# A change to a kernel

A Trainium2 kernel in raw Bass. Each change is traced through the code before it is run; then its result is given, and at the end why.

## The inputs

From the reference program:

~~~python
kernel_name = 'mk_seq_preln_d2_jaxref_r8_c606b5'
~~~

The reference program's inputs, by name, type and shape:

~~~text
L0_attn_data: float32 [4, 256, 512]
L0_attn_weight: float32 [512, 512]
L0_attn_mask: int32 [512, 512]
L0_ffn_weight_int4: int8 [512, 256]
L0_ffn_weight_scale: float16 []
L0_ffn_bias: float16 [512]
L1_attn_codes_attn: int32 [4, 512, 512]
L1_attn_scales_attn: float32 [4, 512, 8]
L1_attn_codes_gu: int32 [2, 1792, 512]
L1_attn_scales_gu: float32 [2, 1792, 8]
L1_attn_codes_down: int32 [512, 1792]
L1_attn_scales_down: float32 [512, 28]
L1_attn_lora_A_h: float32 [6, 16, 512]
L1_attn_lora_A_down: float32 [16, 1792]
L1_attn_lora_B_attn: float32 [4, 512, 16]
L1_attn_lora_B_gu: float32 [2, 1792, 16]
L1_attn_lora_B_down: float32 [512, 16]
L1_ffn_w_gate: float32 [1376, 512]
L1_ffn_w_up: float32 [1376, 512]
L1_ffn_w_down: float32 [512, 1376]
L1_ffn_mlp_output_scale: float32 [512]
L1_ffn_lr_A: float32 [512, 64]
L1_ffn_lr_B: float32 [64, 512]
L1_ffn_up_reorder_index: int32 [512]
L1_ffn_down_reorder_index: int32 [1376]
~~~

## The kernel

This version passes the check below. Parts that the changes do not touch are left out, as marked.

~~~python
from contextlib import ExitStack
import itertools
import numpy as np
import concourse.bass as bass
from concourse import mybir
F32, F32R, F16 = mybir.dt.float32, mybir.dt.float32r, mybir.dt.float16
BF16 = mybir.dt.bfloat16
I8, I32, U32 = mybir.dt.int8, mybir.dt.int32, mybir.dt.uint32
ALU = mybir.AluOpType
ACT = mybir.ActivationFunctionType
AX, AXY = mybir.AxisListType.X, mybir.AxisListType.XY
P = 128
D = 512
T = 1024
NT = T // P
KD = D // P
HT = T // 2
FI = 1792
NG = FI // 256
FF = 1376
NFT = (FF + P - 1) // P
RANK = 16
FP4_BLOCK = 16
KEPT = 128
LR = 64
EPS = 1e-5
NF4_SHIFT = 4096.0
LEAST_LARGE = 1.5 * 2.0 ** 22
TIES_UP = 1.0 + 2.0 ** -22
NF4 = np.array([-1.0, -0.6961928009986877, -0.5250730514526367, -0.39491748809814453, -0.28444138169288635,
                -0.18477343022823334, -0.09105003625154495, 0.0, 0.07958029955625534, 0.16093020141124725,
                0.24611230194568634, 0.33791524171829224, 0.44070982933044434, 0.5626170039176941,
                0.7229568362236023, 1.0], np.float32)
HITS, FALLS, RISES = 0, 1, 2
LOOK_ORDER = (HITS, FALLS, RISES)
HIT_VALUE = RISES + 2
HIT_CODES = (0, 1, 14, 15)
PE_LOWS = 3
MASK_LOWS = 2
LOW_IN_TURNS = (2, 3, 6, 7)
LATER_SUMS = {("h", 0, 1): 6, ("h", 0, 2): 7, ("h", 1, 0): 4, ("h", 1, 1): 5}
MORE_HOTS = 24
ACT_FALLS = 20
def act_falls(t):
    return t >= ACT_FALLS
def parts_of(t, m):
    return 1 if act_falls(t) else PARTS[m]
def unshift(t):
    return ALONE_SHIFT if act_falls(t) else 1.0 / NF4_SHIFT
def split_done(ln, n):
    return ("act", "tlow", ln, n) if ln < PE_LOWS else ("dve", "tdiff", ln, n)
def hot_ring(t):
    return "hot" if t < MORE_HOTS else "hot8"
FALLING = ((6, 252 / 256, 0), (5, 17 / 256, 0), (4, 103 / 256, -7), (3, 299 / 512, -21))
RISING = ((8, 92 / 256, 105 / 256, 0), (9, 83 / 256, 103 / 256, 0), (10, 121 / 256, 252 / 256, -19),
          (12, 291 / 256, 797 / 256, -10))
PARTS = {HITS: 1, FALLS: 2, RISES: 2}
ALONE_SHIFT = 0.00036367875873111188
FALLING_ALONE = ((6, 131, 131, -1.9111328125), (5, 125, 186, -0.058807373046875), (4, 136, 427, -0.09381103515625),
                 (3, 25, 584, -0.0968017578125))
RISING_ALONE = ((8, 148, 152, 1.478515625), (9, 49, 121, -0.021392822265625), (10, 136, 341, 0.08880615234375),
                (12, 157, 430, 0.1925048828125))
PAIRED_WEIGHTS = 192
def two_factors(value):
    ones = 1.0 + np.arange(1024.0) / 1024.0
    others = np.float16(value / ones)
    i = np.argmin(np.abs(others.astype(np.float64) * ones - value))
    return ones[i], others[i]
def nf4_tables():
    codes = np.arange(16.0)
# ... lines 71 to 108 left out
    codes = np.arange(16.0)
# ... lines 110 to 130 left out
def constants():
    ident = np.eye(P, dtype=np.float32)
    groups = np.kron(np.eye(4, dtype=np.float32), np.ones((32, 32), np.float32))
    channel = np.arange(D, dtype=np.float32).reshape(KD, P).T.copy()
    levels, diag = nf4_tables()
    return {"c_ident": ident, "c_groups": groups, "c_channel": channel, "c_levels": levels, "c_diag": diag}
CU = 2
INT4_RATE = 0.6
EARLY_RATE = 1.4
ATT_RATE = 1.0
NF4_RATE = 0.86
MAX_RATE = 1.0
FP4_RATE = 0.8
CHUNKS = [(f, min(512, FF - f)) for f in range(0, FF, 512)]
PER = FF * D // P
GM_PARTS = [(c, min(2 * D, PER - c)) for c in range(0, PER, 2 * D)]
GM_ALL = [(name, i) for name in ("gate", "up", "down") for i in range(len(GM_PARTS))]
HN = NT // 2
AHEAD = tuple((NG - 1, n) for n in range(HN, HN + 3))
SCALED_AT = {(0, 0): (0, 1), (0, 2): (1, HN), (HN - 1, 0): (HN, NT)}
NB_X = (D - KEPT) // FP4_BLOCK
NB_H = FF // FP4_BLOCK
OUTER = {"gate": [4, 4, 3], "up": [4, 4, 3], "down": [KD] * 3}
STREAM = [(name, c) for name in ("gate", "up", "down") for c in range(len(CHUNKS))]
def row_tiles(c):
    f0, w = CHUNKS[c]
    return [(t, min(P, w - t * P)) for t in range((w + P - 1) // P)]
class Plan:
    def __init__(self):
        self.steps, self.nth, self.kinds = [], {}, {}
        self.rings, self.slot, self.freed = {}, {}, {}
        self.dma_sum, self.dma_at = {}, {}
    def note(self, kind, *key):
        self.kinds[kind] = self.kinds.get(kind, 0) + 1
        self.nth[(kind, *key)] = self.kinds[kind]
    def add(self, kind, *key):
        self.note(kind, *key)
        self.steps.append((kind, *key))
    def take(self, ring, size, key, *freed_by):
        users = self.rings.setdefault(ring, [])
        n = len(users)
        self.slot[(ring, key)] = n % size
        self.freed[(ring, key)] = users[n - size] if n >= size else ()
        users.append(freed_by)
    def inherit(self, ring, slots):
        self.rings[ring] = [next((u for i, u in reversed(list(enumerate(self.rings.get(old, [])))) if i % size == slot),
                                 ()) for old, size, slot in slots]
    def sends(self, name, key, n=1):
        self.dma_sum[name] = self.dma_sum.get(name, 0) + 16 * n
        self.dma_at[key] = (name, self.dma_sum[name])
class Side:
    def __init__(self, gen, rate=1.0):
        self.gen, self.rate, self.owed = gen, rate, 0.0
    def step(self):
        self.owed += self.rate
        while self.owed >= 1.0:
            self.owed -= 1.0
            next(self.gen, None)
def weave(main, *sides):
    for _ in main:
        for side in sides:
            side.step()
def drain(gen):
    for _ in gen:
        pass
def nf4_jobs():
    jobs, last_of = [], {}
# ... lines 198 to 201 left out
        jobs.append(dict(of=("attn", 3), k0=k0, lora="out", last=True, fresh=True, after=None))
    n_attn = len(jobs)
    def add_gate_up(g):
        for k0 in range(0, KD, CU):
            jobs.append(dict(of=("gu", g), k0=k0, lora=("gu", g), last=True, fresh=True,
                             after=("gu", g - 2, 1) if g >= 2 else ("block", 1 + g)))
        last_of["gu", g] = len(jobs) - 1
    def add_down(g):
        jobs.append(dict(of=("down", g), k0=2 * (g % 2), lora=("down", g), last=True, fresh=True,
                         after=("d", g - 2, 1) if g >= 2 else ("merged",)))
        last_of["down", g] = len(jobs) - 1
# ... lines 213 to 219 left out
    sides = {}
    for side in ("left", "right"):
# ... lines 222 to 237 left out
        for n, it in enumerate(items):
            it["n"] = n
        sides[side] = items
    return sides
def make_plan():
    p = Plan()
    jobs, n_attn, last_of = nf4_jobs()
    p.jobs, p.n_attn, p.last_of = jobs, n_attn, last_of
    through, made, unsettled, halved = {None}, [0], [], []
    p.turns = 0
    def turn_bank(key, *freed_by):
        p.take("turn", 2, key, *freed_by)
        p.turns += 1
    def fetch(i):
        p.add("fetch", i)
        p.sends("raw_in", ("raw", i))
    def cast(i):
        p.add("cast", i)
    def ship(i):
        p.add("ship", i)
        p.sends("codes_out", ("codes", i))
    def spread(t):
        if t < CU * len(jobs):
            p.add("spread", t)
            p.sends(f"rep_in{t % 2}", ("rep", t))
    def scales(t):
        if t < CU * len(jobs):
            p.add("scales", t)
            p.sends(f"sc_in{t % 3}", ("sc", t), 1 if jobs[t // CU]["lora"] == "qkv" else 2)
    sides, rests = lora_items(jobs), []
    p.sides = sides
    def lora_load(side, n):
        if n < len(sides[side]):
            p.add("lora_load", side, n)
            p.sends(f"lora_{side}", ("lora", side, n), 2 if sides[side][n]["name"][0] == "qkv" else 3)
    def stacks(i):
        for side, items in sides.items():
            for n, it in enumerate(items):
                if it["split"] == i:
                    p.add("stack", side, n)
                    rests.append((side, n))
    def stack_rests():
        while rests:
            side, n = rests.pop(0)
            p.add("rest", side, n)
            lora_load(side, n + 1)
    def hits(t):
        if t == MORE_HOTS:
            assert ("merge_mm", KD - 1) in p.nth
            p.inherit("hot8", [("hot", 6, i) for i in range(6)])
            p.rings["hot8"] += [(("pe", "merge_mm", KD - 1),)] * 2
        for m in LOOK_ORDER:
            p.add("ramp" if m == RISES or m == FALLS and act_falls(t) else "hit", t, m)
            p.take(hot_ring(t), 6 if t < MORE_HOTS else 8, (t, m), ("pe", "spent", t, m))
    def look(t):
        p.add("look", t)
        for m in LOOK_ORDER:
            p.note("spent", t, m)
    def lora(t):
        if jobs[t // 2]["last"]:
            p.add("lora", t)
            p.note("made", t)
            unsettled.append(t)
    def assemble(t):
        j = jobs[t // 2]
        p.add("assemble", t)
        p.note("scaled", t)
        if not j["fresh"]:
            p.note("merged", t)
            if not j["last"]:
                p.take("q_out", 2, ("z", t), ("dve", "merged", t))
    def high_parts():
        while unsettled:
            p.add("high_part", unsettled[0])
            halved.append(unsettled.pop(0))
    def low_parts():
        while halved:
            p.add("low_part", halved.pop(0))
    def nf4_weights():
        p.add("load_rest")
# ... lines 318 to 322 left out
        cast(1)
        ship(1)
        fetch(2)
        hits(0)
        yield
        tiles = 2 * len(jobs)
        for t in range(tiles + 1):
            i, u = t // CU, t % CU
            high_parts()
            if u == 0 and i + 2 < len(jobs):
                cast(i + 2)
                if i + 3 < len(jobs):
                    fetch(i + 3)
            if u == 1 and i + 2 < len(jobs):
                ship(i + 2)
            spread(t + 2)
            stack_rests()
            if t < tiles:
                look(t)
            if t:
                lora(t - 1)
            low_parts()
            if t + 1 < tiles:
                hits(t + 1)
            if t == 1:
                stacks(0)
            if t and u == 0:
                if i > 1:
                    stacks(i - 1)
                made[0] = i
            yield
            if t < tiles:
                assemble(t)
                scales(t + 3)
            yield
    nf4 = nf4_weights()
    def until(i, *sides):
        while made[0] <= i:
            assert jobs[made[0]]["after"] in through
            next(nf4)
            if made[0] > i:
                break
            for side in sides:
                side.step()
        if any(t // CU <= i for t in unsettled):
            high_parts()
            low_parts()
    def ready_batches():
        while True:
            if made[0] < len(jobs) and jobs[made[0]]["after"] in through:
                next(nf4, None)
            yield
# ... lines 375 to 378 left out
        def load(n):
            if n < len(GM_ALL):
                p.add("gm_load", *GM_ALL[n])
                p.sends(f"wide_in{n % 2}", ("gm", *GM_ALL[n]))
# ... lines 383 to 393 left out
        def gather(n):
            if n < len(STREAM):
                name, c = STREAM[n]
                p.add("gather", name, c)
                p.sends(f"gather_in{n % 2}", ("gather", name, c), len(row_tiles(c)) if name == "down" else KD)
        def finish(key):
            p.add("wfinish", *key)
            p.sends(f"q_out{p.slot['q_out', ('w', *key)]}", ("wstored", *key))
# ... lines 402 to 407 left out
            def turn(o):
                p.add("wturn", name, c, o)
                turn_bank(("w", name, c, o), ("dve", "wread", name, c, o))
# ... lines 411 to 430 left out
    def stats(ln, n):
        p.add("stats", ln, n)
        if n % HN == HN - 1:
            p.add("var", ln, n // HN)
    def known(ln, half):
        if ("known", ln, half) not in p.nth:
            p.add("known", ln, half)
            p.note("sqrt", ln, half)
    def norm(ln, n):
        known(ln, n // HN)
        p.add("norm", ln, n)
        p.take("ztok", 2, ("norm", ln, n), ("pe", "turn", ln, n))
# ... lines 443 to 467 left out
    def product(blk, n):
        p.add("product", blk, n)
        if blk == 2:
            p.note("biased", n)
        p.take("main", 3, ("product", blk, n), ("dve", "add", blk, n))
        if n == NT - 1:
            through.add(("block", blk))
    def add(blk, n):
        p.add("add", blk, n)
        stats(blk, n)
# ... lines 478 to 495 left out
    def int4_weights():
        yield
        p.add("int4_wide")
        for low in range(2):
            for t in range(2):
                p.add("int4_mul", low, t)
                yield
# ... lines 503 to 584 left out
    def turn_early(n):
        p.add("turn", 3, n)
        turn_bank(("ln", 3, n), split_done(3, n))
    def split_early(n):
        p.add("tsplit", 3, n)
        p.add("tdiff", 3, n)
# ... lines 591 to 623 left out
        def gather_row(i):
            p.add("rowfetch", c, i)
            p.take(ring, size, ("row", c, i), ("pe", "rowturn", c, i))
            p.sends(f"{ring}_in{p.slot[ring, ('row', c, i)]}", ("row", c, i))
# ... lines 628 to 640 left out
    def turn4(key, *freed_by):
        p.take("turn4", 4, key, *freed_by)
    def main4(key, *freed_by):
        p.take("main4", 4, key, *freed_by)
# ... lines 645 to 664 left out
    def norm4_rest():
        yield from range(HN)
        yield None
        yield from norm_turn(3, HN)
        yield None
        yield None
    def permuted():
        turned = multiplied = None
        for n in norm4_rest():
            if turned is not None:
                p.add("pprod", turned)
                main4(("p", turned), ("dve", "ptake", turned))
            if multiplied is not None:
                p.add("ptake", multiplied)
                if multiplied == HN + 1:
                    p.add("rec", "x", 0, 0)
            multiplied, turned = turned, n
            yield
# ... lines 683 to 697 left out
    def turn_bank(key, *freed_by):
        p.turn_in4.add(key)
        turn4(key, *freed_by)
# ... lines 701 to 709 left out
    def low_a(half):
        p.add("low_a", half)
        main4(("la", half), ("dve", "low_take", half))
    def low_b(*tiles):
        for n in tiles:
            p.add("low_b", n)
            (turn4 if n in LOW_IN_TURNS else main4)(("lb", n), ("act", "low_sum", n))
# ... lines 717 to 721 left out
        def multiply(item):
            if item and item[0] == "h":
                p.add("hprod", *item)
                if item[2] == 0:
                    main4(("d", item[1]), ("dve", "fin", item[1]))
# ... lines 727 to 785 left out
    def down_rows(c):
        for ch in range(KD):
            key = ("down", c, ch)
            p.add("drow", c, ch)
            p.take("down", 4, key, ("pe", "drow", c, ch))
            p.sends(f"down_in{p.slot['down', key]}", key)
            turn4(key, ("dve", "drow", c, ch))
            yield
# ... lines 794 to 822 left out
    def __init__(self, eng):
        self.eng, self.met = eng, {}
    def wait_ge(self, sem, value):
        if self.met.get(sem, 0) < value:
            self.eng.wait_ge(sem, value)
            self.met[sem] = value
class Steady:
    def __init__(self, queue, sem):
        self.queue, self.sem, self.n = queue, sem, 0
    def up(self, ins):
        ins.then_inc(self.sem, 1)
        self.n += 1
    def wait_ge(self):
        self.queue.wait_ge(self.sem, self.n)
def program(nc, a, out):
    with ExitStack() as ctx:
        build(nc, a, out, ctx)
def build(nc, a, out, ctx):
    plan = make_plan()
    jobs, n_attn, last_of = plan.jobs, plan.n_attn, plan.last_of
    V, S, G, PE, SP = nc.vector, nc.scalar, nc.gpsimd, nc.tensor, nc.sync
    sems = {}
    def sem(name):
        if name not in sems:
            sems[name] = ctx.enter_context(nc.semaphore(name))
        return sems[name]
    def done(engine, kind, *key):
        return sem(f"{kind}_{engine}"), plan.nth[(kind, *key)]
    def landed(key):
        name, value = plan.dma_at[key]
        return sem(name), value
    def dma_sem(key):
        return sem(plan.dma_at[key][0])
    def vacant(ring, key):
        return [landed(m[1]) if m[0] == "dma" else done(*m) for m in plan.freed[(ring, key)]]
    def sb(name, shape, dt, where=ctx):
        return where.enter_context(nc.sbuf_tensor(name, shape, dt))
    banks = [ctx.enter_context(nc.psum_tensor(f"bank{i}", [P, 512], F32)) for i in range(8)]
# ... lines 861 to 872 left out
    q_out = [sb(f"q_d{i}", [P, 512], F32) for i in range(2)]
# ... lines 874 to 877 left out
    scr = {"gate": nc.dram_tensor("gate_dq", [FF, D], F32).ap(), "up": nc.dram_tensor("up_dq", [FF, D], F32).ap(),
           "down": nc.dram_tensor("down_dq", [D, FF], F32).ap()}
    rooms = [nc.dram_tensor(f"codes{i}", [CU, P, 512], F16).ap() for i in range(4)]
    with ExitStack() as early:
        wide_buf = sb("wide_buf", [P, 4 * D], F32, early)
        raw = sb("raw", [P, CU, 512], I32, early)
        c16 = sb("c16", [P, CU, 512], F16, early)
# ... lines 885 to 887 left out
        wsum = [sb(f"wsum{i}", [P, 512], F32, early) for i in range(2)]
# ... lines 889 to 891 left out
        lora_raw = {"left": sb("lora_left", [P, CU * P], F32, early), "right": sb("lora_right", [P, 512], F32, early)}
# ... lines 893 to 916 left out
    qkv_rest = w_out[1][0:64, KD - 1, :]
# ... lines 918 to 945 left out
    def main(key):
        return banks[plan.slot["main", key]]
    def turn(key):
        if ("turn", key) in plan.slot:
            return banks[3 + plan.slot["turn", key]]
        return banks[(3 + plan.turn4, 5, 6, 4 - plan.turn4)[plan.slot["turn4", key]]]
    def main4(key):
        return banks[(0, 1, 2, 7)[plan.slot["main4", key]]]
    def low_bank(n):
        return turn(("lb", n)) if n in LOW_IN_TURNS else main4(("lb", n))
    def turn_vacant(key):
        return vacant("turn" if ("turn", key) in plan.slot else "turn4", key)
    def tok(n):
        return slice(n * P, (n + 1) * P)
    def half_of(half):
        return slice(half * HT, (half + 1) * HT)
    def weight_of(j):
        what, g = j["of"]
        if what == "attn":
            return w_out if g == 3 else wring[2]
        return wring[g % 2] if what == "gu" else wring[2]
    def weight_vacant(j):
        what, g = j["of"]
        if what == "gu":
            return done("pe", "product", 1 + g, NT - 1) if g < 2 else done("pe", "gu_mm", g - 2, 1, 1, 1)
        if what == "down":
            return done("pe", "dn_mm", g - 2, NT - 1) if g >= 2 else done("pe", "merge_mm", KD - 1)
        return None
    def masked(k):
        return done("pool", "mask_low", k) if k < MASK_LOWS else done("dve", "mask_rest", k)
    def x_settled(ln, n):
        if ln == 0:
            return landed(("x", n))
        return done("dve", "dn_add", NG - 1, n) if ln == 3 else done("dve", "add", ln, n)
    def plain(j):
        return j["lora"] == "qkv"
    def o_bank(half, o):
        return main(("o", half, o)) if o != 3 * (1 - half) else turn(("o", half, o))
    def codes_of(j):
        what, g = j["of"]
        k0 = j["k0"]
        if what == "attn":
            return a["codes_attn_t"][g][k0 * P:(k0 + CU) * P, :]
        if what == "gu":
            return a["codes_gu_t"][g][k0 * P:(k0 + CU) * P, :]
        return a["codes_down_t"][256 * g:256 * g + 256, :]
    def scales_of(t):
        j, u = jobs[t // CU], t % CU
        what, g = j["of"]
        k = j["k0"] + u
        if plain(j):
            return a["scales_qkv"][g][k * P:(k + 1) * P, :]
        if what == "down":
            return a["scales_down_t"][4 * g + 2 * u:4 * g + 2 * u + 2, :]
        return (a["scales_out_t"] if what == "attn" else a["scales_gu_t"][g])[2 * k:2 * k + 2, :]
    def look_bank(t):
        return banks[5 + t % 3]
    def codes_in_place(t):
        return reps[t % 2][:] if t >= CU else first_codes[t][:]
    def raw_codes(t):
        rows = codes_of(jobs[0])[t * P:(t + 1) * P, :].rearrange("(r j) n -> r (j n)", j=4)
        return rows.unsqueeze(1).broadcast_to([32, 4, 4 * 512])
    def lora_rows(it):
        return (64, 2 * 64) if it["name"][0] == "qkv" else (32, 3 * 32)
    def lora_source(it):
        kind, side = it["name"][0], it["side"]
        if kind == "qkv":
            return a["lora_b_qkv"][:, it["name"][1] * P:(it["name"][1] + CU) * P] if side == "left" else a["lora_a_qkv"]
        if kind == "out":
            return a["lora_a_out"][:, it["name"][1] * P:(it["name"][1] + CU) * P] if side == "left" else a["lora_b_out"]
        if kind == "gu":
            return a["lora_a_gu"][:, it["name"][1] * P:(it["name"][1] + CU) * P]
        if kind == "down":
            return a["lora_b_down"]
        what, g = kind
        return a["lora_b_gu"][g] if what == "gu" else a["lora_a_down"][:, 256 * g:256 * g + 256]
    def lora_at(it):
        if it["place"][0] == "slot":
            return lora_slot[it["side"]][it["place"][1]]
        return left_gu[it["place"][1]] if it["side"] == "left" else right_down
    def lora_part(it):
        if it["name"][0] == "qkv":
            return slice(64, 128)
        return slice(32, 64) if it["side"] == "left" else slice(64, 96)
    def pass3(psum, lh, ll, rh, rl, first, last, **kw):
        PE.matmul(psum, lh, rh, start=first, stop=False, **kw)
        PE.matmul(psum, lh, rl, start=False, stop=False, **kw)
        return PE.matmul(psum, ll, rh, start=False, stop=last, **kw)
    def weights_end(queue):
        queue.wait_ge(*done("pe", "spent", 2 * len(jobs) - 1, LOOK_ORDER[-1]))
        queue.wait_ge(*done("pe", "made", 2 * len(jobs) - 1))
        queue.wait_ge(*done("dve", "made", 2 * len(jobs) - 1))
    def phase_ends(queue):
        queue.wait_ge(*done("pe", "dn_mm", NG - 1, NT - 1))
        queue.wait_ge(*done("pe", "wturn", "down", len(CHUNKS) - 1, KD - 1))
        weights_end(queue)
        queue.wait_ge(*done("act", "cast", len(jobs) - 1))
        for name in ("gate", "up", "down"):
            for c in range(len(CHUNKS)):
                for o in range(OUTER[name][c]):
                    queue.wait_ge(*landed(("wstored", name, c, o)))
    def fp4_source(item):
        kind, n, c = item
        if kind == "x":
            return zp[:, n, :], D, D - KEPT, blk[:, n, 0:NB_X], rec[:, n, 0:NB_X]
        f0, w = CHUNKS[c]
        nq = w if c < len(CHUNKS) - 1 else w - KEPT
        b0, b1 = f0 // FP4_BLOCK, (f0 + nq) // FP4_BLOCK
        return hid[:, n, f0:f0 + w], w, nq, blk[:, n, b0:b1], rec[:, n, b0:b1]
    def split_runs(tiles):
        return [(0, sum(nr == P for _, nr in tiles), P)] + [(t, t + 1, nr) for t, nr in tiles if nr < P]
    def turned_view(bank, nr, lo, hi):
        return bank[0:nr, lo * P:hi * P].rearrange("p (k c) -> p k c", c=P)
    def quant_place(item, part, nr, lo, hi):
        kind, n, c = item
        if kind == "x":
            return (xq_h, xq_l)[part][:, lo:hi, tok(n)]
        return hq[plan.slot["hq", item]][part][0:nr, lo:hi, :]
    def item_tiles(item):
        return row_tiles(item[2]) if item[0] == "h" else [(t, P) for t in range(KD)]
    def row_buf(c, i):
        if c == 0:
            return row_bufs[plan.slot["row", ("row", c, i)]]
        return late_bufs[plan.slot["late", ("row", c, i)]]
    def blocks_of(t, nq):
        return t[:, 0:nq].rearrange("p (b c) -> p b c", c=FP4_BLOCK)
    def spread_of(t, rows, nq):
        return t.unsqueeze(2).broadcast_to([rows, nq // FP4_BLOCK, FP4_BLOCK])
    def wround_size(name, c, o):
        f0, fw = CHUNKS[c]
        if name == "down":
            return P, fw, fw if c < len(CHUNKS) - 1 else fw - KEPT
        return min(P, fw - o * P), D, D - KEPT
    def zt_vacant(ln, n):
        if ln in (1, 2):
            return [done("pe", "product", ln, n)]
        return [done("pe", "gu_mm", NG - 1, n // HN, 1, 1)] if ln == 3 else []
    def pair_vacant(c):
        if c == 1:
            return [done("pe", "low_a", 1)]
        return [(sem("hmm_pe"), 2 * plan.nth["hmm", 0, NT - 1])] if c == 2 else []
    def down_vacant(c):
        return [(sem("hmm_pe"), 2 * plan.nth["hmm", 1, NT - 1])] if c < 2 else [
            done("pe", "rowturn", 2, len(plan.rows[2]) - 1)]
    def down_weights(c, part, lo, hi):
        if c < 2:
            return (wring[2], w_more)[c][part][:, lo:hi, :]
        return w_last[part][:] if lo == 2 else w_split[part][:, lo:hi, :]
    def pe_program():
        pe = Queue(PE)
        for step in plan.steps:
            kind, key = step[0], step[1:]
            if kind == "const":
                pe.wait_ge(*landed("const"))
                pe.wait_ge(*done("dve", "const"))
            elif kind == "mask_keep":
                pe.wait_ge(*done("dve", "mask_sum"))
# ... lines 1103 to 1105 left out
            elif kind == "look":
                t, = key
                bank = look_bank(t)
                if t >= 3:
                    pe.wait_ge(*done("dve", "made" if jobs[(t - 3) // 2]["last"] else "scaled", t - 3))
                for m in LOOK_ORDER:
                    if ("ramp", t, m) in plan.nth:
# ... lines 1113 to 1121 left out
                                           stop=m == LOOK_ORDER[-1] and part == parts_of(t, m) - 1,
                                           skip_group_check=True)
                    mm.then_inc(sem("spent_pe"), 1)
            elif kind == "lora":
                t, = key
                j, u = jobs[t // 2], t % 2
                left, right = lora_at(j["left"]), lora_at(j["right"])
                rows, stacked = lora_rows(j["left"])
                for side in ("left", "right"):
                    pe.wait_ge(*done("dve", "rest", side, j[side]["n"]))
                pe.wait_ge(*done("dve", "scaled" if j["fresh"] else "merged", t))
                last = PE.matmul(look_bank(t)[:], left[0:stacked, tok(u)], right[0:stacked, :], start=False,
                                 stop=not plain(j), skip_group_check=True)
                if plain(j):
                    last = PE.matmul(look_bank(t)[:], left[0:rows, tok(u)], qkv_rest, start=False, stop=True,
                                     skip_group_check=True)
                last.then_inc(sem("made_pe"), 1)
            elif kind == "wturn":
                name, c, o = key
# ... lines 1141 to 1320 left out
            elif kind == "low":
                bank = turn(key)
                pe.wait_ge(*done("dve", "minus"))
                pe.wait_ge(*done("act", "take", *key))
                for lo, hi, nr in split_runs(item_tiles(key)):
                    last = PE.matmul(turned_view(bank, nr, lo, hi), minus[0:nr, 0:nr], quant_place(key, 0, nr, lo, hi),
# ... lines 1327 to 1364 left out
    def act_program():
        act = Queue(S)
        for step in plan.steps:
            kind, key = step[0], step[1:]
            if kind == "const":
                act.wait_ge(*landed("const"))
                act.wait_ge(*done("dve", "const"))
            elif kind == "load_x":
                for n in range(HN):
                    S.dma_start(x[:, n, :], x_d[:, n, :]).then_inc(dma_sem(("x", n)), 16)
            elif kind == "fetch":
                i, = key
                if i > 1:
                    act.wait_ge(*done("act", "cast", i - 1))
                S.dma_start(raw[:], codes_of(jobs[i]).rearrange("(u p) o -> p u o", p=P)).then_inc(
                    dma_sem(("raw", i)), 16)
            elif kind == "cast":
                i, = key
                act.wait_ge(*landed(("raw", i)))
                if i > 1:
                    act.wait_ge(*landed(("codes", i - 1)))
                S.copy(c16[:], raw[:]).then_inc(sem("cast_act"), 1)
            elif kind == "known":
                ln, half = key
                act.wait_ge(*done("dve", "var", ln, half))
                S.activation(stats[:, :, 0], mv[:, HN * half:HN * half + HN, 1], ACT.Sqrt).then_inc(
                    sem("sqrt_act"), 1)
            elif kind == "norm":
                ln, n = key
                act.wait_ge(*done("dve", "known", ln, n // HN))
# ... lines 1395 to 1412 left out
            elif kind == "stack":
# ... lines 1414 to 1416 left out
                if it["before"] is not None:
                    act.wait_ge(*done("pe", "made", CU * it["before"] + CU - 1))
                S.copy(lora_at(it)[0:rows, :], lora_raw[key[0]][0:rows, :]).then_inc(sem("stack_act"), 1)
            elif kind == "ramp":
                t, m = key
# ... lines 1422 to 1425 left out
                S.activation(hots[plan.slot[hot_ring(t), (t, m)]][:], codes_in_place(t), ACT.Relu,
                             bias=levels[:, at:at + 1], scale=levels[:, at + 1:at + 2]).then_inc(sem("ramp_act"), 1)
            elif kind == "high_part":
                t, = key
# ... lines 1430 to 1503 left out
                    S.copy(q_out[plan.slot["q_out", key]][:, nq:w], src[:, nq:w]).then_inc(sem("kept_act"), 1)
# ... lines 1505 to 1541 left out
    def dve_program():
        dve = Queue(V)
        steady = Steady(dve, sem("dve_steady"))
        def least_scale(gmax, lo):
            steady.up(V.tensor_scalar(lo, gmax, 1.0 / 2688.0, 1e-12, ALU.mult, ALU.max))
            steady.wait_ge()
            return V.tensor_scalar(lo, lo, 1e-12, None, ALU.mult)
        def magic(ua, um, nq):
            steady.up(V.tensor_scalar(um[:, 0:nq].bitcast(U32), ua[:, 0:nq].bitcast(U32), 0x7F800000, 0x00400000,
                                      ALU.bitwise_and, ALU.bitwise_or))
            steady.wait_ge()
            return V.tensor_scalar(um[:, 0:nq], um[:, 0:nq], 1.5, 2.0 ** 22, ALU.max, ALU.mult)
        for step in plan.steps:
# ... lines 1555 to 1574 left out
            elif kind == "mask_rest":
# ... lines 1576 to 1578 left out
                steady.wait_ge()
                V.tensor_tensor(wring[0][1][:, k, :], wraw[:, k, :], wring[0][0][:, k, :], ALU.subtract).then_inc(
                    sem("mask_rest_dve"), 1)
            elif kind == "stats":
# ... lines 1583 to 1617 left out
            elif kind == "tdiff":
# ... lines 1619 to 1622 left out
                V.tensor_tensor(zt_l[:, :, tok(n)], turned_view(turn(("ln", ln, n)), P, 0, KD), zt_h[:, :, tok(n)],
                                ALU.subtract).then_inc(sem("tdiff_dve"), 1)
            elif kind == "add":
                blk_no, n = key
# ... lines 1627 to 1635 left out
            elif kind == "int4_mul":
# ... lines 1637 to 1641 left out
                        steady.up(V.tensor_scalar(nib, int4_wide, 28, 28, ALU.logical_shift_left, ALU.arith_shift_right))
                    else:
                        steady.up(V.tensor_scalar(nib, int4_wide, 4, None, ALU.arith_shift_right))
                    steady.wait_ge()
                if plan.nth["int4_mul", low, t] > 1:
                    dve.wait_ge(sem("int4_mul_pool"), plan.nth["int4_mul", low, t] - 1)
                V.tensor_scalar(w16, nib[:, t * 512:(t + 1) * 512], scale16, None, ALU.mult).then_inc(
                    sem("int4_mul_dve"), 1)
            elif kind == "rest":
                it = plan.sides[key[0]][key[1]]
                at, raw_at, part = lora_at(it), lora_raw[key[0]], lora_part(it)
                dve.wait_ge(*done("act", "stack", *key))
                if it["name"] == ("qkv",):
                    last = V.tensor_tensor(qkv_rest, raw_at[0:64, :], at[0:64, :], ALU.subtract)
                else:
                    last = V.tensor_tensor(at[part, :], raw_at[part, :], at[part, :], ALU.subtract)
                last.then_inc(sem("rest_dve"), 1)
            elif kind == "hit":
                t, m = key
                dve.wait_ge(*landed(("rep", t)))
                for v in vacant(hot_ring(t), (t, m)):
                    dve.wait_ge(*v)
                hot = hots[plan.slot[hot_ring(t), (t, m)]][:]
                if m == HITS:
                    at, to = (5, 6) if act_falls(t) else (HITS, HIT_VALUE)
                    ins = V.tensor_scalar(hot, codes_in_place(t), levels[:, at:at + 1], levels[:, to:to + 1],
# ... lines 1668 to 1672 left out
            elif kind == "assemble":
# ... lines 1674 to 1680 left out
                elif j["fresh"]:
                    into = wsum[u][:]
                    if t >= 2 and jobs[t // 2 - 1]["last"]:
                        dve.wait_ge(*done("dve", "merged", t - 2))
                else:
                    into = q_out[plan.slot["q_out", ("z", t)]][:]
                    for m in vacant("q_out", ("z", t)):
                        dve.wait_ge(*m)
                bank, sc, to = stays, scales[t % 3][:], into
                if plain(j):
                    bank, to = (v.rearrange("p (b c) -> p b c", c=64) for v in (bank, to))
                    sc = sc[:, 0:8].unsqueeze(2).broadcast_to([P, 8, 64])
                V.scalar_tensor_tensor(to, bank, unshift(t), sc, ALU.mult, ALU.mult).then_inc(
                    sem("scaled_dve"), 1)
                if not j["fresh"]:
                    dve.wait_ge(*done("dve", "scaled", t))
                    V.tensor_tensor(stays if j["last"] else wsum[u][:], wsum[u][:], into, ALU.add).then_inc(
                        sem("merged_dve"), 1)
            elif kind == "low_part":
                t, = key
                j = jobs[t // 2]
                wh, wl = weight_of(j)
                k = j["k0"] + t % 2
                dve.wait_ge(*done("act", "made", t))
                V.tensor_tensor(wl[:, k, :], look_bank(t)[:], wh[:, k, :], ALU.subtract).then_inc(sem("made_dve"), 1)
            elif kind == "gm_max":
                n, w = GM_ALL.index(key), GM_PARTS[key[1]][1]
# ... lines 1708 to 1723 left out
                out_tile = q_out[plan.slot["q_out", ("w", *key)]]
# ... lines 1725 to 1759 left out
            elif kind == "merge":
                i, = key
                dve.wait_ge(*done("act", "merge", i))
                V.scalar_tensor_tensor(at_l[:, i, :], main(("merge", i))[:], 1.0 / 3.0, at_h[:, i, :], ALU.mult,
                                       ALU.subtract).then_inc(sem("merge_dve"), 1)
            elif kind == "o_take":
                half, o = key
                dve.wait_ge(*done("act", "o_take", half, o))
                V.tensor_tensor(zt_l[:, o, half_of(half)], o_bank(half, o)[:], zt_h[:, o, half_of(half)],
                                ALU.subtract).then_inc(sem("o_take_dve"), 1)
            elif kind == "gu_mul":
                g, half, f = key
# ... lines 1772 to 1886 left out
                V.tensor_tensor(blocks_of(q_out[plan.slot["q_out", key]], nq), blocks_of(ua, nq),
                                spread_of(c, P, nq), ALU.mult).then_inc(sem("qturn_dve"), 1)
            elif kind == "hfin":
# ... lines 1890 to 1892 left out
                dve.wait_ge(*done("act", "hfin", c, n))
                dve.wait_ge(sem("hmm_pe"), 2 * plan.nth["hmm", c, n])
                V.tensor_tensor(hv, hv, main4(("u", c, n))[:, 0:w], ALU.mult).then_inc(sem("hup_dve"), 1)
                dve.wait_ge(*done("dve", "hup", c, n))
# ... lines 1897 to 1910 left out
    def pool_program():
        pool = Queue(G)
        def gather(dst, table, rows, key):
            G.indirect_dma_start(dst, None, table, bass.IndirectOffsetOnAxis(ap=rows.bitcast(U32), axis=0)).then_inc(
                dma_sem(key), 16)
        def round_off(ua, um, nq, sem_in, own):
            pool.wait_ge(*sem_in)
            G.tensor_tensor(ua[:, 0:nq], ua[:, 0:nq], um[:, 0:nq], ALU.add).then_inc(own.sem, 1)
            own.n += 1
            own.wait_ge()
            return G.tensor_tensor(ua[:, 0:nq], ua[:, 0:nq], um[:, 0:nq], ALU.subtract)
        own = Steady(pool, sem("pool_steady"))
        for step in plan.steps:
            kind, key = step[0], step[1:]
            if kind == "const":
                pool.wait_ge(*landed("const"))
                pool.wait_ge(*done("dve", "const"))
            elif kind == "mask_low":
                k, = key
                pool.wait_ge(*done("act", "mask_mul", k))
                G.tensor_tensor(wring[0][1][:, k, :], wraw[:, k, :], wring[0][0][:, k, :], ALU.subtract).then_inc(
                    sem("mask_low_pool"), 1)
            elif kind == "int4_mul":
                low, t = key
                pool.wait_ge(*done("dve", "int4_mul", low, t))
                G.tensor_copy(wring[1][0][:, 2 * t + low, :], w16).then_inc(sem("int4_mul_pool"), 1)
# ... lines 1937 to 1972 left out
                G.tensor_tensor(blocks_of(q_out[plan.slot["q_out", ("w", *key)]][0:orow, :], nq), blocks_of(ua, nq),
                                spread_of(cc[:, 0:nq // FP4_BLOCK], orow, nq), ALU.mult).then_inc(
                                    sem("wfinish_pool"), 1)
            elif kind == "gu_mul":
                g, half, f = key
                pool.wait_ge(*done("act", "gu_mul", *key))
                G.tensor_tensor(hs[half][1][:, f, :], ztok[plan.slot["ztok", ("silu", *key)]][:],
                                hs[half][0][:, f, :], ALU.subtract).then_inc(sem("gu_mul_pool"), 1)
            elif kind == "phase":
                phase_ends(pool)
            elif kind == "lr":
                pool.wait_ge(*done("act", "lr"))
                G.tensor_tensor(lrs[1][:, 0, 0:KD * LR], lrw[:, 0:KD * LR], lrs[0][:, 0, 0:KD * LR],
                                ALU.subtract).then_inc(sem("lr_pool"), 1)
            elif kind == "lr_b":
                pool.wait_ge(*done("act", "lr_b"))
                G.tensor_tensor(lr_b[1], lrw[0:LR, KD * LR:], lr_b[0], ALU.subtract).then_inc(sem("lr_b_pool"), 1)
            elif kind == "rowfetch":
                c, i = key
# ... lines 1992 to 2004 left out
    def sp_program():
        sp = Queue(SP)
        for step in plan.steps:
            kind, key = step[0], step[1:]
            if kind == "const":
                for dst, src in ((ztok[0][:, 0:P], "c_ident"), (levels[:], "c_levels"), (diag[:], "c_diag")):
                    SP.dma_start(dst, a[src]).then_inc(dma_sem("const"), 16)
            elif kind == "mask_load":
                mask_v = a["mask_t"].rearrange("(k p) n -> p k n", p=P)
# ... lines 2014 to 2024 left out
                SP.dma_start(packed.rearrange("p (t o) -> p t o", t=2),
                             a["int4_t"].rearrange("(t p) o -> p t o", p=P)).then_inc(dma_sem("int4"), 16)
                SP.dma_start(scale16, a["scale"].broadcast_to([P, 1])).then_inc(dma_sem("int4"), 16)
                SP.dma_start(bias16, a["bias"].broadcast_to([P, D])).then_inc(dma_sem("int4"), 16)
            elif kind == "load_rest":
                for n in range(HN, NT):
                    SP.dma_start(x[:, n, :], x_d[:, n, :]).then_inc(dma_sem(("x", n)), 16)
            elif kind == "ship":
                i, = key
                sp.wait_ge(*done("act", "cast", i))
                if i > 4:
                    sp.wait_ge(*landed(("rep", CU * (i - 4) + CU - 1)))
                SP.dma_start(rooms[i % 4].rearrange("u p n -> p u n"), c16[:]).then_inc(dma_sem(("codes", i)), 16)
            elif kind == "spread":
                t, = key
                sp.wait_ge(*landed(("codes", t // CU)))
                if t >= 2 * CU:
                    sp.wait_ge(*done("dve", "hit", t - 2, HITS if act_falls(t - 2) else FALLS))
                    sp.wait_ge(*done("act", "ramp", t - 2, RISES))
                src = rooms[t // CU % 4][t % CU].rearrange("(r j) n -> r (j n)", j=4)
                SP.dma_start(reps[t % 2][:], src.unsqueeze(1).broadcast_to([32, 4, 4 * 512])).then_inc(
                    dma_sem(("rep", t)), 16)
            elif kind == "scales":
                t, = key
                if t >= 3:
                    sp.wait_ge(*done("dve", "scaled", t - 3))
                if plain(jobs[t // CU]):
                    SP.dma_start(scales[t % 3][:, 0:8], scales_of(t)).then_inc(dma_sem(("sc", t)), 16)
                else:
                    for b in range(2):
                        SP.dma_start(scales[t % 3][64 * b:64 * b + 64, :],
                                     scales_of(t)[b:b + 1, :].broadcast_to([64, 512])).then_inc(dma_sem(("sc", t)), 16)
            elif kind == "lora_load":
                side, n = key
                it = plan.sides[side][n]
                rows, stacked = lora_rows(it)
                if n:
                    sp.wait_ge(*done("dve", "rest", side, n - 1))
                for r0 in range(0, stacked, rows):
                    SP.dma_start(lora_raw[side][r0:r0 + rows, :], lora_source(it)).then_inc(dma_sem(("lora", *key)), 16)
            elif kind == "idx":
                SP.dma_start(up_idx[:], a["up_idx_tiles"]).then_inc(dma_sem("idx"), 16)
                SP.dma_start(down_idx[:], a["down_idx_tiles"]).then_inc(dma_sem("idx"), 16)
                SP.dma_start(mscale[:], a["mlp_scale"]).then_inc(dma_sem("idx"), 16)
            elif kind == "gm_load":
                name, i = key
                n, (c0, w) = GM_ALL.index(key), GM_PARTS[i]
                if n < 2:
                    sp.wait_ge(*done("dve", "int4_mul", 1, 1))
                else:
                    sp.wait_ge(*done("dve", "gm_max", *GM_ALL[n - 2]))
                SP.dma_start(wide_buf[:, n % 2 * 2 * D:n % 2 * 2 * D + w], a[name + "_flat"][:, c0:c0 + w]).then_inc(
                    dma_sem(("gm", *key)), 16)
            elif kind == "wfinish":
# ... lines 2079 to 2083 left out
                else:
                    dst = scr[name][f0 + o * P:f0 + o * P + orow, :]
                sp.wait_ge(*done("dve", "wread", *key))
                sp.wait_ge(*done("pool", "wfinish", *key))
                SP.dma_start(dst, q_out[plan.slot["q_out", ("w", *key)]][0:orow, 0:w]).then_inc(
                    dma_sem(("wstored", *key)), 16)
            elif kind == "phase":
# ... lines 2091 to 2099 left out
            elif kind == "drow":
                c, ch = key
                f0, w = CHUNKS[c]
                for m in vacant("down", ("down", c, ch)):
                    sp.wait_ge(*m)
                SP.dma_start(late_bufs[plan.slot["down", ("down", c, ch)]][:, 0:w],
                             scr["down"][ch * P:(ch + 1) * P, f0:f0 + w]).then_inc(dma_sem(("down", c, ch)), 16)
            elif kind == "fin":
                n, = key
                sp.wait_ge(*done("dve", "fin", n))
                SP.dma_start(out_d[:, n, :], x[:, n, :]).then_inc(dma_sem(("out", n)), 16)
        sp.wait_ge(*landed(("out", NT - 1)))
    pe_program()
    act_program()
# ... lines 2114 to 2116 left out
def kernel(**inputs):
# ... lines 2118 to 2121 left out
    def beside(both):
        by_group = both.reshape(2, FI // 256, 256, both.shape[2])
        return by_group.transpose(1, 3, 0, 2).reshape(FI // 256, both.shape[2], 512)
    lora_a = g["L1_attn_lora_A_h"].reshape(6 * RANK, D)
    lora_b = g["L1_attn_lora_B_attn"].transpose(0, 2, 1).reshape(4 * RANK, D)
    def rows_of(v, n):
        full = np.zeros((n, v.shape[1]), v.dtype)
        full[0:v.shape[0]] = v
        return full
    def beside_ranks(f0):
        full = np.zeros((2 * RANK, 512), np.float32)
        for i in range(2):
            full[RANK * i:RANK * i + RANK, 256 * i:256 * i + 256] = g["L1_attn_lora_B_gu"][i].T[:, f0:f0 + 256]
        return full
    def index_tiles(v):
        full = np.zeros(-(-len(v) // P) * P, v.dtype)
        full[0:len(v)] = v
        return full.reshape(-1, P).T
    def rows_by_turns(codes):
        return codes.reshape(*codes.shape[:-2], -1, 4, 32, codes.shape[-1]).swapaxes(-3, -2).reshape(codes.shape)
# ... lines 2142 to 2169 left out
    aps = {k: nc.dram_tensor("in_" + k, v.shape, mybir.dt.from_np(v.dtype), kind="ExternalInput").ap()
           for k, v in arrays.items()}
    out = nc.dram_tensor("out", [T, D], F32, kind="ExternalOutput").ap()
# ... lines 2173 to 2176 left out
~~~

## The check

Each version is built for the chip and then run in the instruction-level simulator with its race detector on. The run must end, and the outputs must be finite and agree with the reference within bounds. A version can fail by a data race, a semaphore race, a deadlock, NaN or inf, wrong values, a read of memory that it has not written, or a refusal by the build. The simulator fills memory that was never written with NaN and refuses most reads of bytes that still belong to an earlier tile. The race detector takes semaphore waits and drains, with what follows from them, as order. Queue order serves between TensorE's matmuls and transposes, except in the row-tile case below; on another engine it does not order a compute instruction's write after an earlier compute instruction's read, whatever the distance. It also counts as data races, when nothing orders them, two engines on one PSUM bank and 32-partition quadrant, reads included; two matmuls from different row tiles of one tiling mode into one bank and quadrant; and two Pool instructions in which different Q7 cores both read or both write the same 16 partitions, the cores being counted from each operand's start partition. A wait on an engine's compute instruction covers its earlier compute instructions. Most reads of SBUF or PSUM bytes last written under another tensor's name are refused, padding included.

## Change 1, to the kernel above

~~~diff
--- before.py
+++ after.py
@@ -37,6 +37,7 @@
 HIT_CODES = (0, 1, 14, 15)
 PE_LOWS = 3
 MASK_LOWS = 2
+POOL_BATCHES = 9
 LOW_IN_TURNS = (2, 3, 6, 7)
 LATER_SUMS = {("h", 0, 1): 6, ("h", 0, 2): 7, ("h", 1, 0): 4, ("h", 1, 1): 5}
 MORE_HOTS = 24
@@ -49,6 +50,8 @@
     return ALONE_SHIFT if act_falls(t) else 1.0 / NF4_SHIFT
 def split_done(ln, n):
     return ("act", "tlow", ln, n) if ln < PE_LOWS else ("dve", "tdiff", ln, n)
+def rest_kind(it):
+    return "early_rest" if it["split"] < POOL_BATCHES - 2 else "rest"
 def hot_ring(t):
     return "hot" if t < MORE_HOTS else "hot8"
 FALLING = ((6, 252 / 256, 0), (5, 17 / 256, 0), (4, 103 / 256, -7), (3, 299 / 512, -21))
@@ -250,7 +253,7 @@
         p.turns += 1
     def fetch(i):
         p.add("fetch", i)
-        p.sends("raw_in", ("raw", i))
+        p.sends("raw_pool" if 1 < i <= POOL_BATCHES else "raw_in", ("raw", i))
     def cast(i):
         p.add("cast", i)
     def ship(i):
@@ -279,7 +282,7 @@
     def stack_rests():
         while rests:
             side, n = rests.pop(0)
-            p.add("rest", side, n)
+            p.add(rest_kind(sides[side][n]), side, n)
             lora_load(side, n + 1)
     def hits(t):
         if t == MORE_HOTS:
@@ -329,13 +332,13 @@
         for t in range(tiles + 1):
             i, u = t // CU, t % CU
             high_parts()
+            if t == 0:
+                spread(CU)
             if u == 0 and i + 2 < len(jobs):
                 cast(i + 2)
                 if i + 3 < len(jobs):
                     fetch(i + 3)
-            if u == 1 and i + 2 < len(jobs):
                 ship(i + 2)
-            spread(t + 2)
             stack_rests()
             if t < tiles:
                 look(t)
@@ -344,6 +347,7 @@
             low_parts()
             if t + 1 < tiles:
                 hits(t + 1)
+                spread(t + 3)
             if t == 1:
                 stacks(0)
             if t and u == 0:
@@ -1031,6 +1035,19 @@
         PE.matmul(psum, lh, rh, start=first, stop=False, **kw)
         PE.matmul(psum, lh, rl, start=False, stop=False, **kw)
         return PE.matmul(psum, ll, rh, start=False, stop=last, **kw)
+    def rest_done(side, n):
+        kind = rest_kind(plan.sides[side][n])
+        return done("pool" if kind == "early_rest" else "dve", kind, side, n)
+    def subtract_rest(eng, side, n):
+        it = plan.sides[side][n]
+        at, raw_at, part = lora_at(it), lora_raw[side], lora_part(it)
+        if it["name"] == ("qkv",):
+            return eng.tensor_tensor(qkv_rest, raw_at[0:64, :], at[0:64, :], ALU.subtract)
+        return eng.tensor_tensor(at[part, :], raw_at[part, :], at[part, :], ALU.subtract)
+    def cast_done(i):
+        if i < POOL_BATCHES:
+            return done("pool", "cast", i)
+        return sem("cast_act"), plan.nth["cast", i] - plan.nth["cast", POOL_BATCHES - 1]
     def weights_end(queue):
         queue.wait_ge(*done("pe", "spent", 2 * len(jobs) - 1, LOOK_ORDER[-1]))
         queue.wait_ge(*done("pe", "made", 2 * len(jobs) - 1))
@@ -1039,7 +1056,7 @@
         queue.wait_ge(*done("pe", "dn_mm", NG - 1, NT - 1))
         queue.wait_ge(*done("pe", "wturn", "down", len(CHUNKS) - 1, KD - 1))
         weights_end(queue)
-        queue.wait_ge(*done("act", "cast", len(jobs) - 1))
+        queue.wait_ge(*cast_done(len(jobs) - 1))
         for name in ("gate", "up", "down"):
             for c in range(len(CHUNKS)):
                 for o in range(OUTER[name][c]):
@@ -1128,7 +1145,7 @@
                 left, right = lora_at(j["left"]), lora_at(j["right"])
                 rows, stacked = lora_rows(j["left"])
                 for side in ("left", "right"):
-                    pe.wait_ge(*done("dve", "rest", side, j[side]["n"]))
+                    pe.wait_ge(*rest_done(side, j[side]["n"]))
                 pe.wait_ge(*done("dve", "scaled" if j["fresh"] else "merged", t))
                 last = PE.matmul(look_bank(t)[:], left[0:stacked, tok(u)], right[0:stacked, :], start=False,
                                  stop=not plain(j), skip_group_check=True)
@@ -1372,17 +1389,16 @@
             elif kind == "load_x":
                 for n in range(HN):
                     S.dma_start(x[:, n, :], x_d[:, n, :]).then_inc(dma_sem(("x", n)), 16)
-            elif kind == "fetch":
+            elif kind == "fetch" and (key[0] == 1 or key[0] > POOL_BATCHES):
                 i, = key
                 if i > 1:
-                    act.wait_ge(*done("act", "cast", i - 1))
+                    act.wait_ge(*cast_done(i - 1))
                 S.dma_start(raw[:], codes_of(jobs[i]).rearrange("(u p) o -> p u o", p=P)).then_inc(
                     dma_sem(("raw", i)), 16)
-            elif kind == "cast":
+            elif kind == "cast" and key[0] >= POOL_BATCHES:
                 i, = key
                 act.wait_ge(*landed(("raw", i)))
-                if i > 1:
-                    act.wait_ge(*landed(("codes", i - 1)))
+                act.wait_ge(*landed(("codes", i - 1)))
                 S.copy(c16[:], raw[:]).then_inc(sem("cast_act"), 1)
             elif kind == "known":
                 ln, half = key
@@ -1648,14 +1664,8 @@
                 V.tensor_scalar(w16, nib[:, t * 512:(t + 1) * 512], scale16, None, ALU.mult).then_inc(
                     sem("int4_mul_dve"), 1)
             elif kind == "rest":
-                it = plan.sides[key[0]][key[1]]
-                at, raw_at, part = lora_at(it), lora_raw[key[0]], lora_part(it)
                 dve.wait_ge(*done("act", "stack", *key))
-                if it["name"] == ("qkv",):
-                    last = V.tensor_tensor(qkv_rest, raw_at[0:64, :], at[0:64, :], ALU.subtract)
-                else:
-                    last = V.tensor_tensor(at[part, :], raw_at[part, :], at[part, :], ALU.subtract)
-                last.then_inc(sem("rest_dve"), 1)
+                subtract_rest(V, *key).then_inc(sem("rest_dve"), 1)
             elif kind == "hit":
                 t, m = key
                 dve.wait_ge(*landed(("rep", t)))
@@ -1922,7 +1932,21 @@
         own = Steady(pool, sem("pool_steady"))
         for step in plan.steps:
             kind, key = step[0], step[1:]
-            if kind == "const":
+            if kind == "fetch" and 1 < key[0] <= POOL_BATCHES:
+                i, = key
+                pool.wait_ge(*cast_done(i - 1))
+                G.dma_start(raw[:], codes_of(jobs[i]).rearrange("(u p) o -> p u o", p=P)).then_inc(
+                    dma_sem(("raw", i)), 16)
+            elif kind == "cast" and key[0] < POOL_BATCHES:
+                i, = key
+                pool.wait_ge(*landed(("raw", i)))
+                if i > 1:
+                    pool.wait_ge(*landed(("codes", i - 1)))
+                G.tensor_copy(c16[:], raw[:]).then_inc(sem("cast_pool"), 1)
+            elif kind == "early_rest":
+                pool.wait_ge(*done("act", "stack", *key))
+                subtract_rest(G, *key).then_inc(sem("early_rest_pool"), 1)
+            elif kind == "const":
                 pool.wait_ge(*landed("const"))
                 pool.wait_ge(*done("dve", "const"))
             elif kind == "mask_low":
@@ -2031,7 +2055,7 @@
                     SP.dma_start(x[:, n, :], x_d[:, n, :]).then_inc(dma_sem(("x", n)), 16)
             elif kind == "ship":
                 i, = key
-                sp.wait_ge(*done("act", "cast", i))
+                sp.wait_ge(*cast_done(i))
                 if i > 4:
                     sp.wait_ge(*landed(("rep", CU * (i - 4) + CU - 1)))
                 SP.dma_start(rooms[i % 4].rearrange("u p n -> p u n"), c16[:]).then_inc(dma_sem(("codes", i)), 16)
@@ -2059,7 +2083,7 @@
                 it = plan.sides[side][n]
                 rows, stacked = lora_rows(it)
                 if n:
-                    sp.wait_ge(*done("dve", "rest", side, n - 1))
+                    sp.wait_ge(*rest_done(side, n - 1))
                 for r0 in range(0, stacked, rows):
                     SP.dma_start(lora_raw[side][r0:r0 + rows, :], lora_source(it)).then_inc(dma_sem(("lora", *key)), 16)
             elif kind == "idx":
~~~

### Trace

1. The diff by hunk.
- `POOL_BATCHES = 9`; `rest_kind` gives "early_rest" for `it["split"] < 7`.
- `fetch`: fetches 2..9 count on a new semaphore `raw_pool`, the rest on `raw_in`.
- `stack_rests`: the step kind comes from `rest_kind`.
- Tile loop: `spread(CU)` at t = 0; `ship(i + 2)` moves to u = 0; `spread(t + 2)` becomes `spread(t + 3)` after `hits(t + 1)`. Touches `reps`, `rooms`, `rep_in0/1`, `codes_out`.
- New `rest_done`, `subtract_rest`, `cast_done`; `phase_ends`, PE "lora", SP "ship" and "lora_load" use them.
- ACT keeps fetch 1, fetches above 9 and casts from 9 on. DVE "rest" calls `subtract_rest`.
- Pool gains fetch 2..9 into `raw`, cast below 9 into `c16`, and "early_rest" on `lora_at`, `lora_raw`, `qkv_rest`.

2. Cast counts. `codes_in_place` takes job 0 from `first_codes`, and the old test `if i > 1` treats cast 1 as the first, so `nth["cast", i] = i`. Pool runs casts 1..8, and `cast_pool` reaches 1..8. ACT starts at cast 9: `cast_done(9)` = 9 − 8 = 1, which its first increment gives. Cast 10 gives 2; the last gives `len(jobs) - 1 - 8`. The difference form holds whatever precedes cast 1. The counts agree.

3. `raw` and its semaphores. `raw_in`: fetch 1 → 16, fetch 10 → 32, fetch 11 → 48. `raw_pool`: fetch 2 → 16, up to fetch 9 → 128. Can two fetches be in flight on one semaphore? Fetch i waits `cast_done(i - 1)`, and that cast waited `landed(("raw", i - 1))`. Fetch 10 on ACT waits `cast_act >= 1`; cast 9 waited `raw_pool >= 128`, which follows by chain from cast 1 and its wait `raw_in >= 16`. One fetch is in flight at a time, and each overwrite of `raw` follows the cast that read it. The Pool DMA moves int32 to int32 (`raw` is I32).

4. `c16`. Cast i waits `landed(("codes", i - 1))` for i > 1 on Pool and always on ACT (i ≥ 9). Ship i waits `cast_done(i)`. At t = 0 the plan order is cast(2), fetch(3), ship(2), after `ship(1)` in the prologue, so every wait points at an earlier plan step. `codes_out` has one DMA in flight, since ship i follows cast i, which follows codes i − 1.

5. `rooms[i % 4]`. Ship i now stands at t = 2(i − 2), and for i > 4 waits for rep `2(i - 4) + 1`. For i = 5: ship at t = 6 waits rep 3, whose spread is planned at t = 0. Does it also follow the other reader, rep 2? The spreads ahead of it on SP include spread 4..8, and `spread(4)` waits on DVE hit 2, which waited `landed(("rep", 2))`. The earlier reader is covered through that wait on the same sequencer.

6. Spread order. t = 0: spread(2), hits(1), spread(3). t = 1: hits(2), spread(4). Spread(t + 3) needs `("codes", (t + 3) // 2)`: at t = 1 codes 2, shipped at t = 0; at t = 2 spread(5) codes 2; at t = 3 spread(6) codes 3, shipped at t = 2. Its other waits are hit and ramp of t + 1, planned just before. With N = 2·len(jobs) tiles, the last call is t = N − 2, and `spread` drops indices ≥ N; spread(N − 1) comes at t = N − 4. Spreads 2..N − 1 each appear once and in rising order, so `rep_in` sums rise as before. For `act_falls` tiles the wait `("act", "ramp", t - 2, RISES)` covers the earlier FALLS ramp. No cycle arises from this hunk. The prologue lines 318 to 322 are left out.

7. Rest counts. `Plan.note` counts per kind, so "early_rest" and "rest" each number from 1, matching `early_rest_pool` and `rest_dve`. PE "lora" and SP "lora_load" both go through `rest_done`, which picks engine and kind from the same `rest_kind`. At the hand-over, load n waits the Pool rest of n − 1 and ACT "stack" feeds the DVE rest of n. ACT's overwrite of a `lora_at` slot waits `("pe", "made", ...)`, which follows the rest by PE's wait. Lines 1414 to 1416 and `lora_items` are left out.

8. Operand legality on Pool. `raw`, `c16`, `lora_raw` are SBUF; `qkv_rest` is `w_out[1][0:64, KD - 1, :]`, a matmul input and so SBUF. No PSUM operand. The parts start at 32 (left), 64 (right, qkv) or 0. `qkv_rest` and both inputs start at 0. Both inputs of each subtract share a start partition. The Trainium skill does not say whether Pool accepts 32 partitions from partition 32.

9. Neighbours on Pool. `stacks(0)` runs at t = 1 and appends every item with `split == 0`, left side first, then right. The first job with `j["last"]` has `j["left"]` and `j["right"]`, and its `lora` needs both. At t = 2 `stack_rests` drains `rests`: rest left 0, load, rest right 0, load. Both have split 0 < 7, so Pool issues two "early_rest" instructions back to back. The only wait of the second is `pool.wait_ge(*done("act", "stack", *key))`; nothing waits on `early_rest_pool` in `pool_program`, and ACT's stack of the right side does not follow the left rest.

10. Do those two share partitions across cores? With cores counted from each operand's start partition, for a non-qkv pair left reads 32:64 (core 0 on 32–47, core 1 on 48–63) and right reads 64:96: disjoint. For the qkv pair left reads and writes 64:128 from core 0, and the right named `("qkv",)` uses 0:64: disjoint again. The pair itself closes.

11. Rest against cast and the other Pool work. A cast reads `raw` and writes `c16` on 0:128, so partitions 64–79 belong to core 4 and 32–47 to core 2. A rest with part 64:128 or 32:64 reads and writes those partitions as core 0. At t = 2 Pool runs cast(3), fetch(4), then the rests. Fetch(4) executes `pool.wait_ge(*cast_done(3))` on the Pool queue, so cast(3) is complete before the rests. The other direction: at t = 4 cast(4) waits `landed(("raw", 4))` and `landed(("codes", 3))`. Raw 4 was issued before the rests; ship(3) stands on SP before the `lora_load` that waits on the rests. Neither wait follows the rests. So the left rest on 64:128 (core 0 on 64–79) and cast(4) (core 4 on 64–79) both read and both write the same 16 partitions with no semaphore between them. The Trainium skill, "GPSIMD Engine Reference", states that consecutive Pool instructions are no barrier between Q7 cores. `mask_low` and the `int4_mul` copy are also full-width Pool instructions; their places in the plan are left out, and an own wait among them could order some pairs.

12. A second pairing: rests of consecutive batches. Left n waits stack n, which needs load n, which waits `rest_done(side, n - 1)`. Right n likewise. A qkv left on 64:128 and a right on 64:96 both start at 64, so the cores match; left 32:64 against the qkv right on 0:64 differ, but the left load sits on SP behind the load that waited on that right rest, if one is planned. This closes or stays minor.

13. Weighing. Counts, `raw`, `c16`, `rooms` and `reps` all close. The open item is step 11: a partial-partition rest followed by a full-width cast on Pool, with different cores on the same partitions and no printed wait between them, on every schedule. The doubt is whether the cross-core rule needs the same bytes; as stated it names partitions only. A build refusal of the partition-offset Pool operand is possible but unsupported. The forecast is a data race between Pool instructions.

Verdict before the run: it fails with a data race (chance of passing: 45 in 100).

### Result

The version failed with a data race.

~~~text
RaceCondition: Serialization hazard (Pool instruction with Q7 core 0 reading SBUF partitions 64-79 then Pool instruction with Q7 core 4 reading SBUF partitions 64-79): the earlier instruction is Pool instruction #15 and engine Pool is only synchronized with Pool instructions through #13 when the current instruction issues; two Q7 cores both reading, or both writing, the same 16 SBUF partitions at the same time can corrupt data and hang the Pool engine (seen on trn2 hardware). Make the Pool engine wait for the earlier instruction's completion before it issues the current one.
Earlier instruction:
I-8365 :  PL TensorTensor wait:S[stack_act]>=1 out=[dt.float32r@left_slot0_set+16384:[[256, 64], [1, 256]]] in=[dt.float32@lora_left_set+16384:[[256, 64], [1, 256]], dt.float32r@left_slot0_set+16384:[[256, 64], [1, 256]]] op=AluOpType.subtract  update:S[early_rest_pool]++1
Current instruction:
I-8369 :  PL TensorCopy wait:S[int4_mul_dve]>=2 out=[dt.float32r@w1_h_set+1024:[[2048, 128], [1, 512]]] in=[dt.float16@q_m1_set:[[1024, 128], [1, 512]]]  update:S[int4_mul_pool]++1
~~~

## Trying a fix

Step 11 found it: the left `early_rest` on 64:128 is instruction #15 with core 0 on 64-79, and the full-width `int4_mul` copy, named there, puts core 4 on them with Pool synchronized only through #13. The repair needs Pool waits on both sides of each rest.

~~~diff
--- before.py
+++ after.py
@@ -1931,6 +1931,9 @@
             return G.tensor_tensor(ua[:, 0:nq], ua[:, 0:nq], um[:, 0:nq], ALU.subtract)
         own = Steady(pool, sem("pool_steady"))
+        before_rest = {}
         for step in plan.steps:
             kind, key = step[0], step[1:]
+            if kind in ("mask_low", "int4_mul", "wfinish"):
+                before_rest[kind] = done("pool", kind, *key)
             if kind == "fetch" and 1 < key[0] <= POOL_BATCHES:
                 i, = key
@@ -1946,5 +1949,8 @@
             elif kind == "early_rest":
                 pool.wait_ge(*done("act", "stack", *key))
+                for earlier in before_rest.values():
+                    pool.wait_ge(*earlier)
                 subtract_rest(G, *key).then_inc(sem("early_rest_pool"), 1)
+                pool.wait_ge(*rest_done(*key))
             elif kind == "const":
                 pool.wait_ge(*landed("const"))
~~~

After each rest Pool waits for its completion, so no later copy or cast overlaps it. Before each rest it waits for the latest `mask_low`, `int4_mul` and `wfinish`; casts are covered by the fetch behind them. Every wait names an instruction already issued on the same queue, so none can deadlock. A left-out Pool kind just before a rest, or a second fault hidden by the first, remains the risk. Chance of passing: 80 in 100.

The patched version failed with a data race.

~~~text
RaceCondition: Serialization hazard (Pool instruction with Q7 core 4 reading SBUF partitions 64-79 then Pool instruction with Q7 core 0 reading SBUF partitions 64-79): the earlier instruction is Pool instruction #31 and engine Pool is only synchronized with Pool instructions through #28 when the current instruction issues; two Q7 cores both reading, or both writing, the same 16 SBUF partitions at the same time can corrupt data and hang the Pool engine (seen on trn2 hardware). Make the Pool engine wait for the earlier instruction's completion before it issues the current one.
Earlier instruction:
I-8407 :  PL TensorTensor wait:S[norm_act]>=14 out=[dt.float32@x_set+2560:[[4096, 128], [1, 512]]] in=[dt.float32@x_set+2560:[[4096, 128], [1, 512]], dt.float16@q_a0_set:[[1024, 128], [1, 512]]] op=AluOpType.add  update:S[biased_pool]++1
Current instruction:
[cut]
~~~

### A second try, on top of the first

The first fault is gone; the first patch fell short on the side before a rest. Its list held `mask_low`, `int4_mul` and `wfinish`, not `biased`, which `product` notes for `blk == 2`. The new message names that full-width add as Pool #31, with core 4 on 64-79 and Pool synchronized only through #28. The current instruction is cut; its core 0 on 64-79 fits an operand from 64, so likely the next `early_rest`. Its printed waits cover stack and three kinds, none after #31. As left-out Pool kinds may do the same, the repair takes the list from `plan.nth`, whose keys stand in plan order: the latest count of every kind with a `_pool` semaphore noted before the rest. `cast` is skipped, as Pool counts only part of it and `fetch` already waits for it.

~~~diff
--- before.py
+++ after.py
@@ -1039,4 +1039,13 @@
         kind = rest_kind(plan.sides[side][n])
         return done("pool" if kind == "early_rest" else "dve", kind, side, n)
+    def pool_before_rest(key):
+        latest = {}
+        for entry, value in plan.nth.items():
+            if entry == ("early_rest", *key):
+                break
+            name = f"{entry[0]}_pool"
+            if entry[0] != "cast" and name in sems:
+                latest[name] = value
+        return [(sem(name), value) for name, value in latest.items()]
     def subtract_rest(eng, side, n):
         it = plan.sides[side][n]
@@ -1931,9 +1940,6 @@
             return G.tensor_tensor(ua[:, 0:nq], ua[:, 0:nq], um[:, 0:nq], ALU.subtract)
         own = Steady(pool, sem("pool_steady"))
-        before_rest = {}
         for step in plan.steps:
             kind, key = step[0], step[1:]
-            if kind in ("mask_low", "int4_mul", "wfinish"):
-                before_rest[kind] = done("pool", kind, *key)
             if kind == "fetch" and 1 < key[0] <= POOL_BATCHES:
                 i, = key
@@ -1949,5 +1955,5 @@
             elif kind == "early_rest":
                 pool.wait_ge(*done("act", "stack", *key))
-                for earlier in before_rest.values():
+                for earlier in pool_before_rest(key):
                     pool.wait_ge(*earlier)
                 subtract_rest(G, *key).then_inc(sem("early_rest_pool"), 1)
~~~

Each rest now waits for `biased` and any other counted Pool kind planned before it, and Pool still waits after the rest, so both directions close. The new risk is a left-out kind that Pool counts only in part, like `cast`, or increments at a later step than its note: its wait would deadlock. A Pool instruction without such a semaphore could still race, unless a wait on a later Pool compute instruction covers it. Both seem less likely than a pass. Chance of passing: 77 in 100.

The patched version passed the check.

The rests stay on Pool with completion waits on both sides, and the check passes; no chip ran it. The patch cures the fault but adds more order than needed: the qkv right rest on 0:64 matches full-width cores and would need neither wait against a full-width neighbour. The second try inferred the current instruction, and that left-out kinds beyond `biased` needed the list is not proven, as no run tested that alone. Which Pool kinds the list holds rests on left-out lines.

## Why change 1 failed

Two Pool instructions in which different Q7 cores both read, or both write, the same 16 partitions need a completion wait or an explicit drain between them, whatever the tensors. The rule comes from the check, which counts cores from each operand's start partition. The `int4_mul` copy waits only on DVE, whose chain reaches an earlier Pool copy and not the rest. Before the change the rest ran on DVE, and the printed Pool operands start at partition 0 wherever their start is shown.

The message of the second run shows the same rule in the other order: core 4 of the full-width `biased` add, then core 0 of an instruction whose lines are cut. That this instruction is a rest is inferred. If it is, its wait on ACT "stack" did not reach the add, which is #31, since Pool was synchronized only through #28.

The first message reports corruption and hangs on trn2. The Trainium skill, "GPSIMD Engine Reference", states that consecutive Pool instructions do not order the cores.

The trace in hindsight. The forecast was right, and step 11 decided it. It named cast(4); the message names the `int4_mul` copy, which step 11 listed as unplaced. The cast pair was not reported: step 11's "no semaphore between them" holds only if no later `int4_mul` copy, through its wait on DVE, orders the rest before cast(4), and the places of those copies are left out. For the other direction step 11 showed only that a fetch orders a cast before the rests; it did not reach the full-width `biased` add, whose lines are left out. The patched version orders both sides. Settled: the rule needs shared partitions, not bytes, and the build took the operand starting at 64. Steps 2, 6, 7, 9, 10 and 12 rested on left-out lines.

To carry over. When an instruction moves onto Pool, compare its operands with those of the Pool instructions before and after it, on any tensor. Where different cores, counted from each operand's start partition, both read or both write the same 16 partitions, look for a wait chain from the earlier instruction's completion to the later one.
